# A change to a kernel

A Trainium2 kernel in raw Bass. Each change is traced through the code before it is run; then its result is given, and at the end why.

## The inputs

From the reference program:

~~~python
kernel_name = 'mk_audio_tower_d1_tok_audfeat512_r4_b3d935'
~~~

The reference program's inputs, by name, type and shape:

~~~text
x: float32 [64, 125, 64]
L0_tok_W: float32 [128, 320]
L0_tok_b: float32 [128]
L0_tok_gamma: float32 [128]
L0_tok_beta: float32 [128]
L0_attn_Wq: float32 [128, 128]
L0_attn_bq: float32 [128]
L0_attn_Wk: float32 [128, 128]
L0_attn_bk: float32 [128]
L0_attn_Wv: float32 [128, 128]
L0_attn_bv: float32 [128]
L0_attn_Wo: float32 [128, 128]
L0_attn_bo: float32 [128]
L0_ffn_Wr: float32 [128, 4]
L0_ffn_br: float32 [4]
L0_ffn_Wgate: float32 [4, 128, 4]
L0_ffn_bgate: float32 [4, 4]
L0_ffn_W1: float32 [16, 128, 512]
L0_ffn_W3: float32 [16, 128, 512]
L0_ffn_W2: float32 [16, 512, 128]
~~~

## The kernel

This version passes the check below. Parts that the changes do not touch are left out, as marked.

~~~python
from contextlib import ExitStack
import concourse.bass as bass
import numpy as np
from concourse import mybir
ALU = mybir.AluOpType
ACT = mybir.ActivationFunctionType
AX = mybir.AxisListType
F32 = mybir.dt.float32
F32R = mybir.dt.float32r
BF16 = mybir.dt.bfloat16
I32 = mybir.dt.int32
U32 = mybir.dt.uint32
BATCH, TIME, D_IN = 64, 125, 64
CONTEXT = 5
SEQ = TIME - (CONTEXT - 1)
N_TOK = BATCH * SEQ
D = 128
HEADS, DH = 8, 16
EPS = 1e-5
GROUPS, PER_GROUP = 4, 4
EXPERTS = GROUPS * PER_GROUP
PICKED = 4
HID = 512
HC = HID // 128
TOP_P = 0.9
P = 128
CHUNK_B = 4
CHUNKS = BATCH // CHUNK_B
CHUNK = CHUNK_B * SEQ
ROW_W = D
ROW_ID = D + EXPERTS
ROW = D + EXPERTS + 4
TILE = 512
SUB = TILE // P
CAP = N_TOK + TILE
TILES = (N_TOK * PICKED) // TILE + EXPERTS
LOGITS = GROUPS + EXPERTS
ROWS = 4
assert TILES % ROWS == 0
# ... lines 40 to 50 stand in the diff
def ds(at, n):
    return bass.ds(at, n)
def audio_tower(nc, x_t, conv_w, col_params, row_params, rope_tab, attn_w, route_w, expert_w, out):
    routed = nc.dram_tensor("routed", (EXPERTS * CAP + TILE, ROW), F32, kind="Internal").ap()
    with ExitStack() as ctx:
        def sb(name, shape, dt=F32):
            return ctx.enter_context(nc.sbuf_tensor(name, shape, dt))
        def sem(name):
            return ctx.enter_context(nc.semaphore(name))
# ... lines 60 to 77 left out
        xn_all = sb("xn_all", [P, BATCH * D])
        logits = sb("logits", [SEQ, BATCH, LOGITS])
# ... lines 80 to 89 left out
        xn = sb("xn", [SEQ, 2, D])
        xn2 = sb("xn2", [SEQ, 2, D])
        cm3 = sb("cm3", [P, 2, 3, SEQ])
        q_a = sb("q_a", [P, SEQ])
        q_b = sb("q_b", [P, SEQ])
# ... lines 95 to 101 stand in the diff
        rz = sb("rz", [SEQ, HEADS])
        att = sb("att", [SEQ, 2, HEADS, DH])
        less = sb("less", [SEQ, 160])
        pmax = sb("pmax", [SEQ, R * PROBS])
        first_p = sb("first_p", [SEQ, R * PROBS])
        second_p = sb("second_p", [SEQ, R * PROBS])
        part = sb("part", [SEQ, R * PROBS])
        ratio = sb("ratio", [SEQ, 2, R * PROBS])
        pairs = sb("pairs", [SEQ, R * PROBS, 4, 4])
        tie = sb("tie", [SEQ, 4, 4])
        rank = sb("rank", [SEQ, R * PROBS * 4])
        picks = sb("picks", [SEQ, 2, R, LOGITS])
# ... lines 114 to 123 stand in the diff
        place2 = flat[:, 128:384].rearrange("p (k b e) -> p k b e", k=2, e=EXPERTS)
        by_group = flat[:, 384:448].rearrange("p (k b g) -> p k b g", k=2, g=GROUPS)
        by_pick = flat[:, 448:576].rearrange("p (a k b g) -> p a k b g", a=2, k=2, g=GROUPS)
        slots_f = sb("slots_f", [SEQ, PICKED * R])
        slots = sb("slots", [SEQ, PICKED * R], U32)
        stage = sb("stage", [SEQ, R, ROW])
        tok_id = sb("tok_id", [SEQ, R])
# ... lines 131 to 161 left out
        scores_ps = bank("scores_ps", (P, 2, 512))
        pt_ps = bank("pt_ps", (P, 2, 512))
        proj_ps = bank("proj_ps")
        dve_ps = bank("dve_ps")
# ... lines 166 to 173 stand in the diff
        v_ps = proj_ps[0:SEQ, 3 * SEQ:3 * SEQ + D]
        h_tok_ps, wo_ps, logit_ps = dve_ps[0:SEQ, 0:D], dve_ps[0:SEQ, D:2 * D], dve_ps[0:SEQ, 2 * D:2 * D + LOGITS]
        o_cm_ps = o_ps[:, 0:2 * SEQ].rearrange("p (s i) -> p s i", s=2)
        o_tok_ps = o_ps[0:SEQ, 0:2 * D].rearrange("p (h e) -> p h e", e=32)
        w_in = sem("w_in")
        x_in = [sem(f"x_in{i}") for i in range(4)]
# ... lines 180 to 183 left out
        scores_done, scores_read, exp_done = sem("scores_done"), sem("scores_read"), sem("exp_done")
        otr_done, att_ready = sem("otr_done"), sem("att_ready")
        tr3_done, tr3_read = sem("tr3_done"), sem("tr3_read")
        pt_done, pt_read = sem("pt_done"), sem("pt_read")
        proj_done, proj_read = sem("proj_done"), sem("proj_read")
        pv_done, o_read = sem("pv_done"), sem("o_read")
        small_done, small_read = sem("small_done"), sem("small_read")
        mv_ready, ln_link, rstd_ready = sem("mv_ready"), sem("ln_link"), sem("rstd_ready")
        xn_ready, xn2_ready, row_ready = sem("xn_ready"), sem("xn2_ready"), sem("row_ready")
        stats1_done, h1_done, stats2_done, logits_done = sem("stats1_done"), sem("h1_done"), sem("stats2_done"), sem("logits_done")
        rz_done, shift1_done, shift2_done = sem("rz_done"), sem("shift1_done"), sem("shift2_done")
# ... lines 195 to 202 stand in the diff
        rows_in = [sem(f"rows_in{i}") for i in range(ROWS)]
        weights_in = [sem(f"weights_in{i}") for i in range(2)]
        x_done, x_read, gate_done, up_done, silu_done, hid_ready = (
            sem(n) for n in ("x_done", "x_read", "gate_done", "up_done", "silu_done", "hid_ready"))
        x_hi_done, w_hi_done, w_lo_done, hid_done, hid_hi_done = (
            sem(n) for n in ("x_hi_done", "w_hi_done", "w_lo_done", "hid_done", "hid_hi_done"))
# ... lines 209 to 215 stand in the diff
        def need(eng, s, b):
            if isinstance(b, int):
                if b < 0:
                    return
                b = min(b, BATCH - 1)
            eng.wait_ge(s, b + 1)
        def need_step(eng, s, n, first, last):
            if isinstance(n, int):
                if n < first:
# ... lines 225 to 242 stand in the diff
            with eng.Fori(1, TILES // ROWS - 1) as i:
                for u in range(ROWS):
# ... lines 245 to 298 left out
        def _(pool):
# ... lines 300 to 311 left out
            for half in range(2):
# ... lines 313 to 315 left out
                pool.wait_ge(consts, 7 + 2 * half)
                pool.affine_select(out=m, in_=m, compare_op=ALU.is_ge, fill=0.0, base=DH - 1,
                                   pattern=[[DH, 4]], channel_multiplier=-1).then_inc(consts, 1)
                pool.wait_ge(consts, 8 + 2 * half)
# ... lines 320 to 326 stand in the diff
            pool.iota(tok_id[:], pattern=[[SEQ, R]], base=0, channel_multiplier=1,
                      allow_small_or_imprecise_dtypes=True).then_inc(pool_link, 1)
            pool.iota(tile_no[:], pattern=[[1, TILES]], base=0, channel_multiplier=0,
                      allow_small_or_imprecise_dtypes=True).then_inc(pool_link, 1)
            pool.iota(expert_no[:], pattern=[[1, EXPERTS]], base=0, channel_multiplier=0,
                      allow_small_or_imprecise_dtypes=True).then_inc(pool_link, 1)
# ... lines 333 to 337 left out
            pool.iota(pad_rows[:, :, ROW_ID], pattern=[[1, SUB]], base=N_TOK, channel_multiplier=SUB,
                      allow_small_or_imprecise_dtypes=True).then_inc(pool_link, 1)
            pool.wait_ge(pool_link, 13)
            pool.affine_select(out=tie[:], in_=tie[:], compare_op=ALU.is_ge, fill=1e-37, base=0,
                               pattern=[[1, 4], [-1, 4]], channel_multiplier=0).then_inc(pool_link, 1)
            pool.wait_ge(pool_link, 14)
# ... lines 344 to 350 stand in the diff
            pool.wait_ge(tables, 1)
            pool.memset(marker[:], 0.0).then_inc(marked, 1)
            pool.dma_start(routed[EXPERTS * CAP:EXPERTS * CAP + TILE, :].rearrange("(p s) c -> p s c", s=SUB),
                           pad_rows[:]).then_inc(scattered, 16)
            pool.wait_ge(bn_var, 1)
# ... lines 356 to 362 stand in the diff
                    need_step(pool, mv_ready, n, LN_FIRST, LN_LAST)
                    pool.tensor_tensor(var_eps[:, u % 2, a:z], mv[:, u % 2, a:z, 1], eps_t[0:SEQ, a:z], ALU.add).then_inc(ln_link, 1)
                    need_step(pool, ln_link, n, LN_FIRST, LN_LAST)
                    pool.tensor_tensor(rstd[:, u % 2, a:z], var_eps[:, u % 2, a:z], minus_half[0:SEQ, a:z],
                                       ALU.pow).then_inc(rstd_ready, 1)
                if ok(n - 5):
                    need(pool, xn2_ready, n - 5)
                    pool.tensor_copy(xn_all[0:SEQ, ds((n - 5) * D, D)],
                                     xn2[:, (u - 5) % 2, :]).then_inc(row_ready, 1)
# ... lines 372 to 385 stand in the diff
                pool.wait_ge(y_rows_ready, t + 1)
                if since(t, 1):
# ... lines 388 to 409 left out
        def _(pe):
            pe.wait_ge(w_in, 16 * 7)
            for c in range(CHUNKS):
# ... lines 413 to 418 left out
                for i, rows in ((0, P), (2, P), (4, 64)):
                    src = conv_in[0:rows, c * CHUNK_B * TIME:(c + 1) * CHUNK_B * TIME].rearrange("p (b t) -> p b t", t=TIME)
                    mm = pe.matmul(conv_ps[c % 2][:, 0:CHUNK], conv_sb[0:rows, i // 2, :], src[:, :, i:i + SEQ],
                                   start=(i == 0), stop=(i == 4))
# ... lines 423 to 444 stand in the diff
                    x = cm3[:, (u - 1) % 2, 0, :]
                    pe.matmul(qT_ps, wq_sb, x, start=True, stop=True)
                    pe.matmul(qrT_ps, wqr_sb, x, start=True, stop=True)
                    pe.matmul(vT_ps, wv_sb, x, start=True, stop=True)
                    pe.matmul(v_ps, x, wv_sb, start=True, stop=True).then_inc(proj_done, 1)
                if ok(n - 2):
                    need(pe, pt_read, n - 2)
                    need(pe, att_ready, n - 3)
                    for h in range(HEADS):
                        g, s = h % 4, h // 4
                        mm = pe.matmul(o_cm_ps[32 * g:32 * g + 32, s, :], v_tok[:, (u - 2) % 4, h, :],
                                       probs_t[:, u % 2, h, :], start=True, stop=True)
                    mm.then_inc(pv_done, 1)
                if ok(n - 1):
                    need(pe, exp_done, n - 1)
                    need(pe, pt_read, n - 2)
                    for h in range(HEADS):
                        mm = pe.transpose(pt_ps[0:SEQ, h // 4, (h % 4) * SEQ:(h % 4 + 1) * SEQ],
                                          probs[:, (u - 1) % 2, h, :], ident[0:SEQ, 0:SEQ])
                    mm.then_inc(pt_done, 1)
                if ok(n - 2):
                    need(pe, o_read, n - 2)
# ... lines 467 to 479 stand in the diff
                todo = [ok(n + 4), ok(n - 4), ok(n - 6)]
                if any(todo):
                    need_step(pe, tr3_read, n - 1, TR3_FIRST, TR3_LAST)
# ... lines 483 to 488 stand in the diff
                    if todo[1]:
                        mm = pe.matmul(wo_ps, cm3[:, (u - 1) % 2, 1, :], wo_sb, start=True, stop=True)
# ... lines 491 to 497 stand in the diff
                pe.matmul(ps, w_h, x_l, start=False, stop=False)
                return pe.matmul(ps, w_l, x_h, start=False, stop=stop)
# ... lines 500 to 502 left out
            def x_transpose(t, u):
# ... lines 504 to 506 left out
                for s in range(SUB):
                    mm = pe.transpose(x_ps[:, s * P:(s + 1) * P], x_rows[:, u % ROWS, s, 0:D], ident[:])
# ... lines 509 to 547 left out
        def _(act):
            act.wait_ge(w_in, 16 * 7)
            for c in range(CHUNKS):
                act.wait_ge(conv_done, c + 1)
# ... lines 552 to 558 stand in the diff
                                         bias=bn[:, 5:6], scale=bn[:, 4:5]).then_inc(h_ready, 1)
                if ok(n - 2):
                    need(act, pv_done, n - 2)
                    need(act, otr_done, n - 4)
                    nc.scalar.activation(o_sb[:, u % 2, :, :], o_cm_ps, ACT.Copy).then_inc(o_read, 1)
                if ok(n - 1):
                    need(act, pt_done, n - 1)
                    need(act, pv_done, n - 3)
                    for half in range(2):
                        cp = nc.scalar.activation(probs_t[:, (u - 1) % 2, 4 * half:4 * half + 4, :],
                                                  pt_ps[0:SEQ, half, 0:4 * SEQ].rearrange("p (h s) -> p h s", s=SEQ),
# ... lines 570 to 577 stand in the diff
                    need(act, proj_done, n + 1)
                    need_step(act, small_done, n - 1, SMALL_FIRST, SMALL_LAST)
                    runs = [ks] if ks[-1] - ks[0] + 1 == len(ks) else [[k] for k in ks]
                    for r in runs:
                        a, z = r[0], r[-1] + 1
                        cp = nc.scalar.activation(cm3[:, u % 2, a:z, :],
# ... lines 584 to 597 stand in the diff
                    act.wait_ge(weights_in[u % 2], loads(t, u, 2))
# ... lines 599 to 601 left out
                nc.scalar.activation(w_hi[:, u % 2, r], w_raw[:, u % 2, r], ACT.Copy).then_inc(w_hi_done, 1)
# ... lines 603 to 636 left out
        def _(dve):
# ... lines 638 to 644 left out
            nc.vector.tensor_tensor(bn[:, 4:5], bn[:, 3:4], gamma_c, ALU.mult).then_inc(bn_link, 1)
            dve.wait_ge(bn_link, 1)
# ... lines 647 to 653 stand in the diff
                if has1 or has2 or has3:
# ... lines 655 to 657 left out
                if has2:
                    h1 = resid[:, ds(n - 5, 1), :].rearrange("p b d -> p (b d)")
                    nc.vector.scalar_tensor_tensor(out=h1, in0=wo_ps, scalar=shift1[:, ds(n - 5, 1)], in1=h1,
                                                   op0=ALU.add, op1=ALU.add).then_inc(h1_done, 1)
                    need(dve, h1_done, n - 5)
# ... lines 663 to 668 stand in the diff
                if has1:
                    need(dve, stats1_done, n + 3)
                need(dve, stats2_done, n - 5)
                if ok(n - 3):
                    nc.vector.reciprocal(rz[:], o_tok_ps[:, :, DH]).then_inc(rz_done, 1)
# ... lines 674 to 679 left out
                if ok(n - 3):
                    need(dve, rz_done, n - 3)
                    need_step(dve, tr3_done, n - 2, TR3_FIRST, TR3_LAST)
                    nc.vector.tensor_tensor(att[:, (u - 3) % 2, :, :], o_tok_ps[:, :, 0:DH],
                                            rz[:].unsqueeze(2).broadcast_to([SEQ, HEADS, DH]),
# ... lines 685 to 698 stand in the diff
                    sh = shift1[:, ds(n + 3, 1)]
                    nc.vector.scalar_tensor_tensor(out=sh, in0=mv[:, p, 0, 0:1], scalar=-1.0, in1=rstd[:, p, 0:1],
                                                   op0=ALU.mult, op1=ALU.mult)
                    nc.vector.tensor_scalar(rstd1[:, p:p + 1], rstd[:, p, 0:1], 1.0, None, ALU.add).then_inc(shift1_done, 1)
# ... lines 703 to 718 left out
                if ok(n + 2):
# ... lines 720 to 723 left out
                    nc.vector.scalar_tensor_tensor(out=q_b[:], in0=qrT_ps, scalar=bqr_c, in1=rope_sb[:, 1, :],
                                                   op0=ALU.add, op1=ALU.mult).then_inc(rope_link, 1)
                    nc.vector.scalar_tensor_tensor(out=v_heads[:, p, :, :],
                                                   in0=vT_ps.unsqueeze(1).broadcast_to([P, 4, SEQ]), scalar=bv_c,
                                                   in1=head_mask[:].unsqueeze(2).broadcast_to([P, 4, SEQ]),
                                                   op0=ALU.add, op1=ALU.mult)
                    nc.vector.tensor_tensor(v_tok[:, (u + 2) % 4, :, 0:DH], v_ps.rearrange("p (h e) -> p h e", e=DH),
# ... lines 731 to 819 stand in the diff
                count[0] += 1
                ins.then_inc(table_link, 1)
                dve.wait_ge(table_link, count[0])
            dve.wait_ge(stage_ready, ROUTES)
            nc.vector.tensor_copy(ends_i[:], next_row[:]).then_inc(ends_ready, 1)
# ... lines 825 to 891 left out
def lay_out(inputs):
# ... lines 893 to 895 left out
    angle = np.arange(SEQ, dtype=np.float32)[None, :] * np.tile(theta, 2 * HEADS)[:, None]
    sign = np.tile(np.repeat(np.array([-1.0, 1.0], np.float32), DH // 2), HEADS)[:, None]
    scale = np.float32(DH ** -0.5)
    gate, up = (a[k].reshape(EXPERTS, P, HC, P) for k in ("L0_ffn_W1", "L0_ffn_W3"))
    down = a["L0_ffn_W2"].reshape(EXPERTS, HC, P, D).transpose(0, 2, 1, 3)
    arrays = {
        "x_t": a["x"].reshape(BATCH * TIME, D_IN).T,
        "conv_w": a["L0_tok_W"].T,
# ... lines 904 to 910 stand in the diff
    }
    return {k: np.ascontiguousarray(v) for k, v in arrays.items()}
# ... lines 913 to 922 left out
~~~

## The check

Each version is built for the chip and then run in the instruction-level simulator with its race detector on. The run must end, and the outputs must be finite and agree with the reference within bounds. A version can fail by a data race, a semaphore race, a deadlock, NaN or inf, wrong values, a read of memory that it has not written, or a refusal by the build. The simulator fills memory that was never written with NaN and refuses most reads of bytes that still belong to an earlier tile.

## Change 1, to the kernel above

~~~diff
--- before.py
+++ after.py
@@ -40,11 +40,12 @@
 R = 8
 ROUTES = BATCH // R
 PROBS = 1 + GROUPS
-LOOP_FIRST = 8
-ROUTE_AT = 6
-ROUTE_LINKS = 28
-LOOPS = 6
-STEP_FIRST, STEP_END = -4, BATCH + R
+ROUTE_BASE = 2 * R - 1
+LOOP_GROUPS = (1, 5)
+STEP_FIRST, STEP_END = -4, ROUTE_BASE + R * (ROUTES + 1)
+EXP_AT, COUNT_AT, PLACE_AT = 1, 4, 5
+SCATTERS = PICKED * R
+PER_STEP = -(-SCATTERS // (R - 1))
 TR3_FIRST, TR3_LAST = -3, BATCH + 4
 SMALL_FIRST, SMALL_LAST = -4, BATCH + 5
 LN_FIRST, LN_LAST = -3, BATCH + 4
@@ -95,7 +96,7 @@
         q_cm = sb("q_cm", [P, 2, SEQ])
         v_heads = sb("v_heads", [P, 2, 4, SEQ])
         v_tok = sb("v_tok", [SEQ, 4, HEADS, 32])
-        row_max = sb("row_max", [SEQ, HEADS])
+        row_low = sb("row_low", [SEQ, 2, HEADS])
         probs = sb("probs", [SEQ, 2, HEADS, SEQ])
         probs_t = sb("probs_t", [SEQ, 2, HEADS, SEQ])
         o_sb = sb("o_sb", [P, 2, 2, SEQ])
@@ -114,10 +115,10 @@
         weigh = sb("weigh", [SEQ, 2, R, LOGITS])
         chosen = sb("chosen", [SEQ, R, LOGITS])
         sel = sb("sel", [SEQ, EXPERTS, R], BF16)
-        before = sb("before", [SEQ, P], BF16)
+        from_here = sb("from_here", [SEQ, P], BF16)
         ones_b = sb("ones_b", [SEQ, P], BF16)
-        no_carry = sb("no_carry", [P, EXPERTS, R])
-        total = sb("total", [P, EXPERTS, R])
+        no_carry = sb("no_carry", [SEQ, EXPERTS, R])
+        sel_upto = sb("sel_upto", [SEQ, EXPERTS, R], BF16)
         next_row = sb("next_row", [P, EXPERTS])
         flat = pairs[:].rearrange("p q i j -> p (q i j)")
         place = flat[:, 0:128].rearrange("p (b e) -> p b e", e=EXPERTS)
@@ -166,8 +167,9 @@
         act_ps = bank("act_ps")
         o_ps = bank("o_ps")
         conv_ps = [proj_ps, dve_ps]
-        prefix_ps = proj_ps[0:SEQ, 0:P].rearrange("p (e b) -> p e b", b=R)
-        total_ps = proj_ps[:, P:2 * P].rearrange("p (e b) -> p e b", b=R)
+        counts_at = 2 * D + LOGITS
+        count_ps = dve_ps[0:SEQ, counts_at:counts_at + EXPERTS * R].rearrange("p (e b) -> p e b", b=R)
+        total_ps = dve_ps[:, counts_at + EXPERTS * R:counts_at + EXPERTS * (R + 1)]
         gate_ps, up_ps = [scores_ps[:, i, :] for i in range(2)], [pt_ps[:, i, :] for i in range(2)]
         x_ps, y_ps, y_tok_ps = act_ps, [o_ps, proj_ps], dve_ps
         qT_ps, qrT_ps, vT_ps = (proj_ps[:, i * SEQ:(i + 1) * SEQ] for i in range(3))
@@ -195,8 +197,12 @@
         eps_set = sem("eps_set")
         tables, pool_link = sem("tables"), sem("pool_link")
         route_link = sem("route_link")
-        less_ready, exps_ready, sel_ready, prefix_done, prefix_read = (
-            sem(n) for n in ("less_ready", "exps_ready", "sel_ready", "prefix_done", "prefix_read"))
+        less_ready, exps_ready, sel_ready, counts_done, counts_read, place_ready = (
+            sem(n) for n in ("less_ready", "exps_ready", "sel_ready", "counts_done", "counts_read", "place_ready"))
+        pairs_ready, picks_ready, shares_ready, weigh_ready, by_group_ready, slots_ready = (
+            sem(n) for n in ("pairs_ready", "picks_ready", "shares_ready", "weigh_ready", "by_group_ready", "slots_ready"))
+        LINKS = {0: 1, 2: 3, 3: 4, 4: 7, 5: 2, 6: 1, 7: 1}
+        links_of = {v: sem(f"route_link{v}") for v in LINKS}
         stage_x, stage_ready, scattered = sem("stage_x"), sem("stage_ready"), sem("scattered")
         ends_ready, pads_in, table_ready, resid_out = sem("ends_ready"), sem("pads_in"), sem("table_ready"), sem("resid_out")
         table_link, hid_free = sem("table_link"), sem("hid_free")
@@ -209,7 +215,7 @@
         y_done, y_read, y_tok_done, w_link, w_link2, ids_ready, y_rows_ready, added, down_done = (
             sem(n) for n in ("y_done", "y_read", "y_tok_done", "w_link", "w_link2", "ids_ready", "y_rows_ready", "added",
                              "down_done"))
-        max_done, rope_link = sem("max_done"), sem("rope_link")
+        low_done, rope_link = sem("low_done"), sem("rope_link")
         marked = sem("marked")
         def ok(b):
             return not isinstance(b, int) or 0 <= b < BATCH
@@ -225,18 +231,21 @@
                     return
                 n = min(n, last)
             eng.wait_ge(s, n - first + 1)
+        def routed_group(g):
+            return not isinstance(g, int) or 0 <= g < ROUTES
         def steps(eng, step, route=None):
-            for n in range(STEP_FIRST, LOOP_FIRST):
-                step(n, n, (n - LOOP_FIRST) // R)
-            with eng.Fori(0, LOOPS) as g:
-                for u in range(R):
-                    step(g * R + (LOOP_FIRST + u), u, g)
-                    if u == ROUTE_AT and route is not None:
-                        route(g)
-            for n in range(LOOP_FIRST + LOOPS * R, STEP_END):
-                step(n, n, (n - LOOP_FIRST) // R)
-                if n % R == ROUTE_AT and route is not None:
-                    route((n - LOOP_FIRST) // R)
+            def run(n, u, g, v):
+                if not isinstance(n, int) or n < BATCH + R:
+                    step(n, u, g, v)
+                if route is not None:
+                    route(g, v)
+            for n in range(STEP_FIRST, ROUTE_BASE + R * LOOP_GROUPS[0]):
+                run(n, n, (n - ROUTE_BASE) // R, (n - ROUTE_BASE) % R)
+            with eng.Fori(*LOOP_GROUPS) as g:
+                for v in range(R):
+                    run(g * R + (ROUTE_BASE + v), ROUTE_BASE + v, g, v)
+            for n in range(ROUTE_BASE + R * LOOP_GROUPS[1], STEP_END):
+                run(n, n, (n - ROUTE_BASE) // R, (n - ROUTE_BASE) % R)
         def tiles(eng, tile):
             for t in range(ROWS):
                 tile(t, t)
@@ -320,7 +329,7 @@
             pool.memset(ones_e[:], 1.0).then_inc(pool_link, 1)
             pool.memset(pad_rows[:], 0.0).then_inc(pool_link, 1)
             pool.memset(tie[:], 0.0).then_inc(pool_link, 1)
-            pool.memset(before[:], 0.0).then_inc(pool_link, 1)
+            pool.memset(from_here[:], -1.0).then_inc(pool_link, 1)
             pool.memset(ones_b[:], 1.0).then_inc(pool_link, 1)
             pool.memset(no_carry[:], 1.0).then_inc(pool_link, 1)
             pool.memset(stage[:, :, ROW_ID + 1:ROW], 0.0).then_inc(pool_link, 1)
@@ -344,7 +353,7 @@
             pool.affine_select(out=tie[:], in_=tie[:], compare_op=ALU.not_equal, fill=1.0, base=0,
                                pattern=[[1, 4], [-1, 4]], channel_multiplier=0).then_inc(pool_link, 1)
             pool.wait_ge(pool_link, 15)
-            pool.affine_select(out=before[:], in_=before[:], compare_op=ALU.is_ge, fill=1.0, base=0,
+            pool.affine_select(out=from_here[:], in_=from_here[:], compare_op=ALU.is_ge, fill=0.0, base=0,
                                pattern=[[-1, P]], channel_multiplier=1).then_inc(pool_link, 1)
             pool.wait_ge(pool_link, 16)
             pool.memset(no_carry[:, :, 0:1], 0.0).then_inc(tables, 1)
@@ -356,7 +365,7 @@
             pool.tensor_scalar(bn[:, 2:3], bn[:, 1:2], EPS, None, ALU.add).then_inc(bn_rstd, 1)
             pool.wait_ge(bn_rstd, 1)
             pool.tensor_tensor(bn[:, 3:4], bn[:, 2:3], minus_half[:, 0:1], ALU.pow).then_inc(bn_rstd, 1)
-            def step(n, u, group):
+            def step(n, u, g, v):
                 ks = [k for k, b in ((0, n + 3), (1, n - 5)) if ok(b)]
                 if ks:
                     a, z = ks[0], ks[-1] + 1
@@ -372,14 +381,18 @@
             def mark(before):
                 pool.wait_ge(marked, before + 1)
                 pool.tensor_tensor(marker[:], eps_t[:, 0:1], eps_t[:, 0:1], ALU.add).then_inc(marked, 1)
-            def route(g):
-                pool.wait_ge(stage_ready, g + 1)
-                mark(g)
-                for b in range(R):
-                    for k in range(PICKED):
-                        pool.indirect_dma_start(
-                            out=routed, out_offset=bass.IndirectOffsetOnAxis(ap=slots[:, k * R + b:k * R + b + 1], axis=0),
-                            in_=stage[:, b, :], in_offset=None).then_inc(scattered, 16)
+            def scatter(g, first, end):
+                if first == 0:
+                    pool.wait_ge(stage_x, g + 1)
+                    pool.wait_ge(stage_ready, g + 1)
+                    mark(g)
+                for i in range(first, end):
+                    pool.indirect_dma_start(
+                        out=routed, out_offset=bass.IndirectOffsetOnAxis(ap=slots[:, i:i + 1], axis=0),
+                        in_=stage[:, i % R, :], in_offset=None).then_inc(scattered, 16)
+            def route(g, v):
+                if routed_group(g - 1) and v > 0:
+                    scatter(g - 1, (v - 1) * PER_STEP, min(v * PER_STEP, SCATTERS))
             steps(pool, step, route)
             pool.wait_ge(resid_out, 16 * (ROUTES + 1))
             def add_rows(t, u):
@@ -423,22 +436,20 @@
                 mm.then_inc(conv_done, 1)
             pe.wait_ge(conv_read, CHUNKS)
             pe.wait_ge(consts, 10)
-            def prefix(g):
+            def counts(g):
                 pe.wait_ge(sel_ready, g + 1)
-                pe.matmul(prefix_ps, before[:, 0:SEQ], sel[:], start=True, stop=True)
-                pe.matmul(total_ps, ones_b[:], sel[:], start=True, stop=True).then_inc(prefix_done, 1)
-                pe.wait_ge(prefix_read, g + 1)
-            def step(n, u, group):
+                pe.matmul(count_ps, ones_b[:, 0:SEQ], sel_upto[:], start=True, stop=False)
+                pe.matmul(count_ps, from_here[:, 0:SEQ], sel[:], start=False, stop=True)
+                pe.matmul(total_ps, ones_b[:], sel_upto[:, :, R - 1], start=True, stop=True).then_inc(counts_done, 1)
+            def step(n, u, g, v):
                 if ok(n):
                     need(pe, proj_read, n)
-                    need(pe, scores_read, n - 1)
+                    need(pe, exp_done, n - 1)
                     for half in range(2):
                         r = slice(64 * half, 64 * half + 64)
                         mm = pe.matmul(scores_ps[0:SEQ, half, 0:4 * SEQ], q_cm[r, u % 2, :],
                                        v_heads[r, u % 2, :, :], start=True, stop=True)
                     mm.then_inc(scores_done, 1)
-                if u % R == ROUTE_AT + 1 and not (isinstance(n, int) and n < LOOP_FIRST):
-                    prefix(group)
                 if ok(n + 2):
                     need_step(pe, tr3_read, n - 1, TR3_FIRST, TR3_LAST)
                     need(pe, proj_read, n + 1)
@@ -467,13 +478,13 @@
                     for s in range(2):
                         mm = pe.transpose(o_ps[0:SEQ, s * D:(s + 1) * D], o_sb[:, u % 2, s, :], ident[:])
                     mm.then_inc(otr_done, 1)
-                group = [(0, n + 3, xn_ready, xn[:, (u + 3) % 2, :]),
+                moved = [(0, n + 3, xn_ready, xn[:, (u + 3) % 2, :]),
                          (1, n - 3, att_ready, att[:, (u - 3) % 2, :, :].rearrange("p h e -> p (h e)")),
                          (2, n - 5, xn2_ready, xn2[:, (u - 5) % 2, :])]
-                group = [g for g in group if ok(g[1])]
-                if group:
+                moved = [m for m in moved if ok(m[1])]
+                if moved:
                     need_step(pe, tr3_read, n - 1, TR3_FIRST, TR3_LAST)
-                    for k, b, ready, src in group:
+                    for k, b, ready, src in moved:
                         need(pe, ready, b)
                         mm = pe.transpose(act_ps[:, k * SEQ:(k + 1) * SEQ], src, ident[0:SEQ, 0:SEQ])
                     mm.then_inc(tr3_done, 1)
@@ -483,6 +494,10 @@
                     need(pe, small_read, n + 3)
                     need(pe, h1_done, n - 5)
                     need(pe, logits_done, n - 7)
+                    if v == PLACE_AT and routed_group(g):
+                        pe.wait_ge(counts_read, g + 1)
+                    if v == COUNT_AT and routed_group(g):
+                        counts(g)
                     if todo[0]:
                         need(pe, h_ready, n + 4)
                         mm = pe.transpose(h_tok_ps, h_cm[:, u % 2, :], ident[:])
@@ -491,7 +506,11 @@
                     if todo[2]:
                         mm = pe.matmul(logit_ps, cm3[:, (u - 1) % 2, 2, :], route_sb[:], start=True, stop=True)
                     mm.then_inc(small_done, 1)
-            steps(pe, step)
+            def route(g, v):
+                if isinstance(g, int) and g == ROUTES - 1 and v == COUNT_AT:
+                    need(pe, logits_done, BATCH - 1)
+                    counts(g)
+            steps(pe, step, route)
             def product(ps, w, x, start, stop):
                 (w_h, w_l), (x_h, x_l) = w, x
                 pe.matmul(ps, w_h, x_h, start=start, stop=False)
@@ -552,7 +571,7 @@
                 nc.scalar.activation(y_all[:, c * CHUNK:(c + 1) * CHUNK], conv_ps[c % 2][:, 0:CHUNK], ACT.Relu,
                                      bias=conv_b).then_inc(conv_read, 1)
             act.wait_ge(bn_ready, 1)
-            def step(n, u, group):
+            def step(n, u, g, v):
                 if ok(n + 4):
                     need_step(act, small_done, n - 2, SMALL_FIRST, SMALL_LAST)
                     nc.scalar.activation(h_cm[:, u % 2, :], y_all[:, ds((n + 4) * SEQ, SEQ)], ACT.Identity,
@@ -570,8 +589,12 @@
                                                   ACT.Copy)
                     cp.then_inc(pt_read, 1)
                 if ok(n):
-                    need(act, scores_read, n)
-                    nc.scalar.activation(probs[:, u % 2, :, :], probs[:, u % 2, :, :], ACT.Exp).then_inc(exp_done, 1)
+                    need(act, low_done, n)
+                    need(act, pt_done, n - 2)
+                    for h in range(HEADS):
+                        ex = nc.scalar.activation(probs[:, u % 2, h, :], scores_ps[0:SEQ, h // 4, (h % 4) * SEQ:(h % 4 + 1) * SEQ],
+                                                  ACT.Exp, bias=row_low[:, u % 2, h:h + 1], scale=-1.0)
+                    ex.then_inc(exp_done, 1)
                 ks = [k for k, b in ((0, n + 3), (1, n - 3), (2, n - 5)) if ok(b)]
                 if ks:
                     need_step(act, tr3_done, n, TR3_FIRST, TR3_LAST)
@@ -584,14 +607,15 @@
                                                   act_ps[:, a * SEQ:z * SEQ].rearrange("p (k s) -> p k s", s=SEQ),
                                                   ACT.Copy)
                     cp.then_inc(tr3_read, 1)
-            def route(g):
-                act.wait_ge(row_ready, g * R + R)
-                act.wait_ge(scattered, g * (16 * PICKED * R) + 16)
-                act.wait_ge(tables, 1)
-                nc.scalar.activation(stage[:, :, 0:D], xn_all[0:SEQ, ds(g * (R * D), R * D)].rearrange("p (b d) -> p b d", d=D),
-                                     ACT.Copy).then_inc(stage_x, 1)
-                act.wait_ge(less_ready, g + 1)
-                nc.scalar.activation(less[:], less[:], ACT.Exp).then_inc(exps_ready, 1)
+            def route(g, v):
+                if v == 0 and routed_group(g - 1):
+                    act.wait_ge(row_ready, g * R)
+                    act.wait_ge(scattered, (g - 1) * (16 * SCATTERS) + 16)
+                    nc.scalar.activation(stage[:, :, 0:D], xn_all[0:SEQ, ds((g - 1) * (R * D), R * D)].rearrange("p (b d) -> p b d", d=D),
+                                         ACT.Copy).then_inc(stage_x, 1)
+                if v == EXP_AT and routed_group(g):
+                    act.wait_ge(less_ready, g + 1)
+                    nc.scalar.activation(less[:], less[:], ACT.Exp).then_inc(exps_ready, 1)
             steps(act, step, route)
             def weights_hi(t, u, q):
                 if q == 0:
@@ -647,7 +671,7 @@
             nc.vector.tensor_tensor(bn[:, 2:3], bn[:, 0:1], bn[:, 4:5], ALU.mult).then_inc(bn_link, 1)
             dve.wait_ge(bn_link, 2)
             nc.vector.tensor_tensor(bn[:, 5:6], beta_c, bn[:, 2:3], ALU.subtract).then_inc(bn_ready, 1)
-            def step(n, u, group):
+            def step(n, u, g, v):
                 p = u % 2
                 x, r2 = (u + 3) % 2, (u - 5) % 2
                 has1, has2, has3 = ok(n + 3), ok(n - 5), ok(n - 7)
@@ -663,6 +687,8 @@
                 if has3:
                     nc.vector.tensor_tensor(logits[:, ds(n - 7, 1), :].rearrange("p b l -> p (b l)"), logit_ps,
                                             route_b, ALU.add).then_inc(logits_done, 1)
+                if v == PLACE_AT and routed_group(g):
+                    read_counts(g)
                 if has2:
                     nc.vector.bn_stats(stat6[:, 1, :], h1).then_inc(stats2_done, 1)
                 need(dve, otr_done, n - 3)
@@ -685,14 +711,10 @@
                                             ALU.mult).then_inc(att_ready, 1)
                 if ok(n):
                     need(dve, scores_done, n)
-                    sc = scores_ps[0:SEQ, :, 0:4 * SEQ].rearrange("p a (h j) -> p a h j", j=SEQ)
-                    mx = row_max[:].rearrange("p (a h) -> p a h", a=2)
-                    nc.vector.tensor_reduce(mx, sc, AX.X, ALU.max).then_inc(max_done, 1)
-                    need(dve, max_done, n)
-                    need(dve, pt_done, n - 2)
-                    nc.vector.tensor_tensor(probs[:, p, :, :].rearrange("p (a h) j -> p a h j", a=2), sc,
-                                            mx.unsqueeze(3).broadcast_to([SEQ, 2, 4, SEQ]),
-                                            ALU.subtract).then_inc(scores_read, 1)
+                    need(dve, exp_done, n - 2)
+                    nc.vector.tensor_reduce(row_low[:, p, :].rearrange("p (a h) -> p a h", a=2),
+                                            scores_ps[0:SEQ, :, 0:4 * SEQ].rearrange("p a (h j) -> p a h j", j=SEQ), AX.X,
+                                            ALU.min).then_inc(low_done, 1)
                 if has1 or has2:
                     need_step(dve, rstd_ready, n, LN_FIRST, LN_LAST)
                 if has1:
@@ -731,89 +753,110 @@
                                             bv_row.rearrange("p (h e) -> p h e", e=DH), ALU.add)
                     need(dve, rope_link, n + 2)
                     nc.vector.tensor_tensor(q_cm[:, p, :], q_a[:], q_b[:], ALU.add).then_inc(proj_read, 1)
-            links = sem("route_step")
-            def route(g):
-                at = [0]
+            def over(x, n=4):
+                return x.unsqueeze(2).broadcast_to([SEQ, R * PROBS, n])
+            prob = less[:].rearrange("p (q i) -> p q i", i=4)
+            def read_counts(g):
+                dve.wait_ge(counts_done, g + 1)
+                nc.vector.tensor_tensor(place.rearrange("p b e -> p e b"), count_ps,
+                                        next_row[0:SEQ, :].unsqueeze(2).broadcast_to([SEQ, EXPERTS, R]), ALU.add).then_inc(place_ready, 1)
+                dve.wait_ge(place_ready, g + 1)
+                nc.vector.tensor_tensor(next_row[:], next_row[:], total_ps, ALU.add).then_inc(counts_read, 1)
+            def route(g, v):
+                if v == 0 and routed_group(g - 1):
+                    to_stage(g - 1)
+                if not routed_group(g) or v not in LINKS:
+                    return
+                links, at = links_of[v], [0]
+                steps_links = LINKS[v]
                 def link(ins):
                     at[0] += 1
                     ins.then_inc(links, 1)
-                    dve.wait_ge(links, g * ROUTE_LINKS + at[0])
-                lg = logits[:, ds(g * R, R), :].rearrange("p b (q i) -> p (b q) i", i=4)
-                prob = less[:].rearrange("p (q i) -> p q i", i=4)
-                def over(x, n=4):
-                    return x.unsqueeze(2).broadcast_to([SEQ, R * PROBS, n])
-                dve.wait_ge(logits_done, g * R + R)
-                link(nc.vector.tensor_reduce(pmax[:], lg, AX.X, ALU.max))
-                nc.vector.tensor_tensor(prob, lg, over(pmax[:]), ALU.subtract).then_inc(less_ready, 1)
-                dve.wait_ge(exps_ready, g + 1)
-                link(nc.vector.tensor_reduce(part[:], prob, AX.X, ALU.add))
-                link(nc.vector.reciprocal(first_p[:], part[:]))
-                link(nc.vector.tensor_tensor(prob, prob, over(first_p[:]), ALU.mult))
-                q4 = [SEQ, R * PROBS, 4, 4]
-                link(nc.vector.tensor_tensor(pairs[:], prob.unsqueeze(2).broadcast_to(q4), prob.unsqueeze(3).broadcast_to(q4),
-                                             ALU.subtract))
-                link(nc.vector.tensor_tensor(pairs[:].rearrange("p q i j -> p q (i j)"), pairs[:].rearrange("p q i j -> p q (i j)"),
-                                             tie[:].rearrange("p i j -> p (i j)").unsqueeze(1).broadcast_to([SEQ, R * PROBS, 16]),
-                                             ALU.is_ge))
-                link(nc.vector.tensor_reduce(rank[:].rearrange("p (q i) -> p q i", i=4), pairs[:], AX.X, ALU.add))
-                nc.vector.tensor_scalar(picks[:, 0, :, :].rearrange("p b l -> p (b l)"), rank[:], 0.0, None, ALU.is_equal)
-                nc.vector.tensor_scalar(picks[:, 1, :, :].rearrange("p b l -> p (b l)"), rank[:], 1.0, None, ALU.is_equal)
-                link(nc.vector.tensor_scalar(chosen[:].rearrange("p b l -> p (b l)"), rank[:], 2.0, None, ALU.is_lt))
-                ch_g = chosen[:, :, 0:GROUPS]
-                ch_e = chosen[:, :, GROUPS:].rearrange("p b (g e) -> p b g e", e=PER_GROUP)
-                nc.vector.tensor_tensor(sel[:].rearrange("p (g e) b -> p g e b", e=PER_GROUP),
-                                        ch_e.rearrange("p b g e -> p g e b"),
-                                        ch_g.rearrange("p b g -> p g b").unsqueeze(2).broadcast_to([SEQ, GROUPS, PER_GROUP, R]),
-                                        ALU.mult).then_inc(sel_ready, 1)
-                flat = weigh[:, 0, :, :].rearrange("p b l -> p (b l)")
-                link(nc.vector.tensor_tensor(flat, less[:], picks[:, 1, :, :].rearrange("p b l -> p (b l)"), ALU.mult))
-                link(nc.vector.tensor_reduce(second_p[:], flat.rearrange("p (q i) -> p q i", i=4), AX.X, ALU.add))
-                link(nc.vector.tensor_tensor(part[:], first_p[:], second_p[:], ALU.add))
-                link(nc.vector.tensor_scalar(part[:], part[:], TOP_P, None, ALU.is_le))
-                link(nc.vector.tensor_tensor(second_p[:], second_p[:], part[:], ALU.mult))
-                link(nc.vector.tensor_tensor(part[:], first_p[:], second_p[:], ALU.add))
-                link(nc.vector.tensor_scalar(part[:], part[:], 1e-9, None, ALU.add))
-                link(nc.vector.reciprocal(pmax[:], part[:]))
-                nc.vector.tensor_tensor(ratio[:, 0, :], first_p[:], pmax[:], ALU.mult)
-                link(nc.vector.tensor_tensor(ratio[:, 1, :], second_p[:], pmax[:], ALU.mult))
-                half = ratio[:].rearrange("p k (b q) -> p k b q", q=PROBS)[:, :, :, 0]
-                link(nc.vector.tensor_scalar(half, half, GROUPS ** -0.5, None, ALU.mult))
-                for k in range(2):
-                    last = nc.vector.tensor_tensor(weigh[:, k, :, :].rearrange("p b (q i) -> p (b q) i", i=4),
-                                                   picks[:, k, :, :].rearrange("p b (q i) -> p (b q) i", i=4),
-                                                   over(ratio[:, k, :]), ALU.mult)
-                link(last)
-                link(nc.vector.tensor_tensor(weigh[:, 0, :, :], weigh[:, 0, :, :], weigh[:, 1, :, :], ALU.add))
-                dve.wait_ge(stage_x, g + 1)
+                    dve.wait_ge(links, g * steps_links + at[0])
+                flat_picks = [picks[:, k, :, :].rearrange("p b l -> p (b l)") for k in range(2)]
+                if v == 0:
+                    lg = logits[:, ds(g * R, R), :].rearrange("p b (q i) -> p (b q) i", i=4)
+                    dve.wait_ge(logits_done, g * R + R)
+                    link(nc.vector.tensor_reduce(pmax[:], lg, AX.X, ALU.max))
+                    nc.vector.tensor_tensor(prob, lg, over(pmax[:]), ALU.subtract).then_inc(less_ready, 1)
+                if v == 2:
+                    dve.wait_ge(exps_ready, g + 1)
+                    link(nc.vector.tensor_reduce(part[:], prob, AX.X, ALU.add))
+                    link(nc.vector.reciprocal(first_p[:], part[:]))
+                    link(nc.vector.tensor_tensor(prob, prob, over(first_p[:]), ALU.mult))
+                    q4 = [SEQ, R * PROBS, 4, 4]
+                    nc.vector.tensor_tensor(pairs[:], prob.unsqueeze(2).broadcast_to(q4), prob.unsqueeze(3).broadcast_to(q4),
+                                            ALU.subtract).then_inc(pairs_ready, 1)
+                if v == 3:
+                    dve.wait_ge(pairs_ready, g + 1)
+                    flat_pairs = pairs[:].rearrange("p q i j -> p q (i j)")
+                    link(nc.vector.tensor_tensor(flat_pairs, flat_pairs,
+                                                 tie[:].rearrange("p i j -> p (i j)").unsqueeze(1).broadcast_to([SEQ, R * PROBS, 16]),
+                                                 ALU.is_ge))
+                    link(nc.vector.tensor_reduce(rank[:].rearrange("p (q i) -> p q i", i=4), pairs[:], AX.X, ALU.add))
+                    nc.vector.tensor_scalar(flat_picks[0], rank[:], 0.0, None, ALU.is_equal)
+                    nc.vector.tensor_scalar(flat_picks[1], rank[:], 1.0, None, ALU.is_equal).then_inc(picks_ready, 1)
+                    link(nc.vector.tensor_scalar(chosen[:].rearrange("p b l -> p (b l)"), rank[:], 2.0, None, ALU.is_lt))
+                    ch_g = chosen[:, :, 0:GROUPS]
+                    ch_e = chosen[:, :, GROUPS:].rearrange("p b (g e) -> p b g e", e=PER_GROUP)
+                    link(nc.vector.tensor_tensor(sel[:].rearrange("p (g e) b -> p g e b", e=PER_GROUP),
+                                                 ch_e.rearrange("p b g e -> p g e b"),
+                                                 ch_g.rearrange("p b g -> p g b").unsqueeze(2).broadcast_to([SEQ, GROUPS, PER_GROUP, R]),
+                                                 ALU.mult))
+                    nc.vector.tensor_tensor_scan(sel_upto[:].rearrange("p e b -> p (e b)"), no_carry[:].rearrange("p e b -> p (e b)"),
+                                                 sel[:].rearrange("p e b -> p (e b)"), 0.0, ALU.mult, ALU.add).then_inc(sel_ready, 1)
+                if v == 4:
+                    dve.wait_ge(picks_ready, g + 1)
+                    flat = weigh[:, 0, :, :].rearrange("p b l -> p (b l)")
+                    link(nc.vector.tensor_tensor(flat, less[:], flat_picks[1], ALU.mult))
+                    link(nc.vector.tensor_reduce(second_p[:], flat.rearrange("p (q i) -> p q i", i=4), AX.X, ALU.add))
+                    link(nc.vector.tensor_tensor(part[:], first_p[:], second_p[:], ALU.add))
+                    link(nc.vector.tensor_scalar(part[:], part[:], TOP_P, None, ALU.is_le))
+                    link(nc.vector.tensor_tensor(second_p[:], second_p[:], part[:], ALU.mult))
+                    link(nc.vector.tensor_tensor(part[:], first_p[:], second_p[:], ALU.add))
+                    link(nc.vector.tensor_scalar(part[:], part[:], 1e-9, None, ALU.add))
+                    nc.vector.reciprocal(pmax[:], part[:]).then_inc(shares_ready, 1)
+                if v == 5:
+                    dve.wait_ge(shares_ready, g + 1)
+                    nc.vector.tensor_tensor(ratio[:, 0, :], first_p[:], pmax[:], ALU.mult)
+                    link(nc.vector.tensor_tensor(ratio[:, 1, :], second_p[:], pmax[:], ALU.mult))
+                    of_groups = ratio[:].rearrange("p k (b q) -> p k b q", q=PROBS)[:, :, :, 0]
+                    link(nc.vector.tensor_scalar(of_groups, of_groups, GROUPS ** -0.5, None, ALU.mult))
+                    for k in range(2):
+                        last = nc.vector.tensor_tensor(weigh[:, k, :, :].rearrange("p b (q i) -> p (b q) i", i=4),
+                                                       picks[:, k, :, :].rearrange("p b (q i) -> p (b q) i", i=4),
+                                                       over(ratio[:, k, :]), ALU.mult)
+                    last.then_inc(weigh_ready, 1)
+                if v == 6:
+                    dve.wait_ge(weigh_ready, g + 1)
+                    nc.vector.tensor_tensor(weigh[:, 0, :, :], weigh[:, 0, :, :], weigh[:, 1, :, :], ALU.add)
+                    dve.wait_ge(counts_read, g + 1)
+                    link(nc.vector.tensor_tensor(place2, picks[:, :, :, GROUPS:],
+                                                 place.unsqueeze(1).broadcast_to([SEQ, 2, R, EXPERTS]), ALU.mult))
+                    nc.vector.tensor_reduce(by_group.rearrange("p k b g -> p (k b g)"),
+                                            place2.rearrange("p k b (g e) -> p (k b g) e", e=PER_GROUP), AX.X,
+                                            ALU.add).then_inc(by_group_ready, 1)
+                if v == 7:
+                    dve.wait_ge(by_group_ready, g + 1)
+                    for gp in range(2):
+                        last = nc.vector.tensor_tensor(by_pick[:, gp, :, :, :], by_group,
+                                                       picks[:, gp, :, 0:GROUPS].unsqueeze(1).broadcast_to([SEQ, 2, R, GROUPS]), ALU.mult)
+                    link(last)
+                    nc.vector.tensor_reduce(slots_f[:], by_pick.rearrange("p a k b g -> p (a k b) g"), AX.X,
+                                            ALU.add).then_inc(slots_ready, 1)
+                assert at[0] == steps_links, (v, at)
+            def to_stage(g):
+                dve.wait_ge(slots_ready, g + 1)
+                dve.wait_ge(tables, 1)
+                dve.wait_ge(scattered, g * (16 * SCATTERS) + 16)
                 nc.vector.tensor_tensor(stage[:, :, ROW_W:ROW_ID].rearrange("p b (g e) -> p b g e", e=PER_GROUP),
                                         weigh[:, 0, :, GROUPS:].rearrange("p b (g e) -> p b g e", e=PER_GROUP),
                                         weigh[:, 0, :, 0:GROUPS].unsqueeze(3).broadcast_to([SEQ, R, GROUPS, PER_GROUP]),
                                         ALU.mult)
                 nc.vector.tensor_copy(stage[:, :, ROW_ID], tok_id[:])
-                link(nc.vector.tensor_scalar(tok_id[:], tok_id[:], float(R * SEQ), None, ALU.add))
-                dve.wait_ge(prefix_done, g + 1)
-                link(nc.vector.tensor_tensor_scan(total[:].rearrange("p e b -> p (e b)"), no_carry[:].rearrange("p e b -> p (e b)"),
-                                                  total_ps.rearrange("p e b -> p (e b)"), 0.0, ALU.mult, ALU.add))
-                pl = place[:].rearrange("p b e -> p e b")
-                link(nc.vector.tensor_tensor(pl, prefix_ps, total[0:SEQ, :, :], ALU.add))
-                link(nc.vector.tensor_tensor(pl, pl, total_ps[0:SEQ], ALU.subtract))
-                last = nc.vector.tensor_tensor(place[:], place[:], next_row[0:SEQ, :].unsqueeze(1).broadcast_to([SEQ, R, EXPERTS]),
-                                               ALU.add)
-                last.then_inc(prefix_read, 1)
-                dve.wait_ge(prefix_read, g + 1)
-                nc.vector.tensor_tensor(next_row[:], next_row[:], total[:, :, R - 1], ALU.add)
-                link(nc.vector.tensor_tensor(place2[:], picks[:, :, :, GROUPS:],
-                                             place[:].unsqueeze(1).broadcast_to([SEQ, 2, R, EXPERTS]), ALU.mult))
-                link(nc.vector.tensor_reduce(by_group[:].rearrange("p k b g -> p (k b g)"),
-                                             place2[:].rearrange("p k b (g e) -> p (k b g) e", e=PER_GROUP), AX.X, ALU.add))
-                for gp in range(2):
-                    last = nc.vector.tensor_tensor(by_pick[:, gp, :, :, :], by_group[:],
-                                                   picks[:, gp, :, 0:GROUPS].unsqueeze(1).broadcast_to([SEQ, 2, R, GROUPS]), ALU.mult)
-                link(last)
-                link(nc.vector.tensor_reduce(slots_f[:], by_pick[:].rearrange("p a k b g -> p (a k b) g"), AX.X, ALU.add))
-                dve.wait_ge(scattered, g * (16 * PICKED * R) + 16)
                 nc.vector.tensor_copy(slots[:], slots_f[:]).then_inc(stage_ready, 1)
-                assert at[0] == ROUTE_LINKS, at
+                dve.wait_ge(stage_ready, g + 1)
+                nc.vector.tensor_scalar(tok_id[:], tok_id[:], float(R * SEQ), None, ALU.add)
             steps(dve, step, route)
             count = [0]
             def link(ins):
@@ -904,7 +947,7 @@
         "col_params": np.stack([a["L0_tok_b"], a["L0_tok_gamma"], a["L0_tok_beta"], a["L0_attn_bq"],
                                 a["L0_attn_bq"][perm], a["L0_attn_bv"]], axis=1),
         "row_params": np.concatenate([a["L0_attn_bv"], a["L0_attn_bo"], a["L0_ffn_br"], a["L0_ffn_bgate"].reshape(-1)]),
-        "rope_tab": np.stack([np.cos(angle) * scale, np.sin(angle) * sign * scale]).astype(np.float32),
+        "rope_tab": np.stack([-np.cos(angle) * scale, -np.sin(angle) * sign * scale]).astype(np.float32),
         "attn_w": np.stack([a["L0_attn_Wq"], a["L0_attn_Wq"][:, perm], a["L0_attn_Wv"], a["L0_attn_Wo"]]),
         "route_w": np.concatenate([a["L0_ffn_Wr"], a["L0_ffn_Wgate"].transpose(1, 0, 2).reshape(D, EXPERTS)], axis=1),
         "expert_w": np.stack([gate, up, down], axis=3).reshape(EXPERTS, P, 3 * HID),
~~~

### Trace

1. Hunks in order.
- Constants: `ROUTE_BASE = 15`, `LOOP_GROUPS = (1, 5)`, `STEP_END = 15 + 8*9 = 87`, `SCATTERS = 32`, `PER_STEP = 5`.
- SBUF: `row_max` becomes `row_low` with two slots; `before` becomes `from_here`; `total` goes; `sel_upto` is new; `no_carry` shrinks to SEQ partitions.
- PSUM: counts move from `proj_ps` to `dve_ps` (`count_ps`, `total_ps`).
- Semaphores: `counts_done`, `counts_read`, `place_ready`, `low_done`, per-step `links_of`, and hand-over semaphores between route parts.
- `steps`: `run` calls `step` only under a condition, and `route` at every step.
- Pool: new constants, and scatters spread over v = 1..7.
- PE: `counts` sits inside `step`, with an extra `route` for the last group.
- ACT: Exp reads `scores_ps` directly; staging and the route Exp are split over v.
- DVE: min-reduce, `read_counts` inside `step`, routing split over v = 0..7, and `to_stage`.
- Host: `rope_tab` is negated.

2. Step ranges. The straight part is n = -4..22. The loop has g = 1..4, so n = 23..54, with `u = ROUTE_BASE + v` = 15..22. n - u = 8g, so parities and the mod 4 slots agree. The tail is n = 55..86. Group 7 has n = 71..78, group 8 has n = 79..86. `step` runs only for `n < BATCH + R` = 72, so group 7 gets `step` at v = 0 (n = 71) only, and route-only steps afterwards.

3. Are the logits ready at v = 0? Group g needs `logits_done >= 8g + 8`, whose last increment is at n - 7 = 8g + 7, so n = 8g + 14, one step before v = 0. For g = 7 that is n = 70. Closed.

4. Negated scores. With both tables negated, `q_cm` gives -s. `ALU.min` gives -max(s). The activation computes `func(scale*in + bias)`, as the Trainium skill's ScalarE page states, so the result is exp(s - max(s)). For `row_low` slot p, DVE waits `exp_done, n - 2` before overwriting; ACT waits `low_done, n`. `probs` is overwritten only after `pt_done, n - 2`. PE overwrites `scores_ps` only after `exp_done, n - 1`, which also covers the DVE read. Is there a bank collision between the DVE read and the ACT read? `need(act, low_done, n)` separates them. Closed.

5. PSUM placement. `counts_at` = 256 + 20 = 276; `count_ps` is 276..403 and `total_ps` is 404..419, inside 512 fp32. The first count matmul has `start=True`, the second accumulates, and only then does the total's start clear the bits. The PSUM page says that clearing leaves data alone, so `count_ps` survives. Later `h_tok_ps`, `wo_ps` and `logit_ps` matmuls use other columns. Closed for values.

6. Does PE write `dve_ps` while DVE reads the counts? At v = 4 PE issues counts and then the small matmuls. At v = 5 PE stops at `pe.wait_ge(counts_read, g + 1)` before its small matmuls. DVE at v = 5 reads the small results of the previous PE step (`wo_ps` for n - 5, written as n - 4 one step earlier; `logit_ps` likewise), then calls `read_counts`. PE's v = 4 small matmuls precede that, and nothing circular appears. Closed for groups whose steps run.

7. Count arithmetic. `ones * sel_upto` sums the inclusive prefix over all tokens in the column. `from_here` starts at -1 and is kept where row - column >= 0, so it subtracts sel for tokens at or after the output token in batch b. What remains is the earlier batches plus the earlier tokens of b, the wanted position. `total_ps` takes `sel_upto[:, :, R - 1]`, the group's total. The values are small integers at most 8 in BF16, and exact. Closed.

8. Links per v: v0 has 1; v2 has 3; v3 has is_ge, rank, chosen, sel = 4; v4 has 7; v5 has 2; v6 has 1; v7 has 1. All match `LINKS`, so the assert holds. The scan reads `sel` after its link, and `pairs` is waited through `pairs_ready`. `place` aliases `pairs`, but it is written at v5 and last used at v7, before the next `pairs` at v2.

9. Scatters. v = 1..6 issue 5 each, v = 7 issues 30..31: total 32. Pool waits `stage_x` and `stage_ready` first. `to_stage(g)` and ACT's staging wait `scattered >= 512g + 16`, which is the pads plus all previous scatters, a full total. `slots` is therefore not overwritten early. For staging of group g - 1 at v = 0, `row_ready >= 8g` covers its rows, since at n = 8g + 15 Pool has copied up to row 8g + 10. Closed.

10. The last group on PE. n for g = 7, v = 4 is 75, so `step(75)` is skipped. The added PE `route` handles it: `if isinstance(g, int) and g == ROUTES - 1 and v == COUNT_AT:` waits `logits_done` 64 and calls `counts(7)`. `sel_ready` reaches 8 from DVE's v = 3 route (n = 74). So `counts_done` reaches 8.

11. The last group on DVE. Who calls `read_counts(7)`? The only call is in `step`: `if v == PLACE_AT and routed_group(g): read_counts(g)`. For g = 7, v = 5, n = 15 + 56 + 5 = 76. `run` tests `n < BATCH + R`, 76 < 72 is false, and `step` is not called. DVE's `route` at v = 5 computes ratios and weights only. It has no counterpart to PE's last-group branch.

12. Could an omitted line supply it? The name is new in this change, so unchanged left-out lines cannot call it, and the DVE `route` stands complete in the hunk. The increments of `counts_read` come solely from the final instruction of `read_counts`: group 0 at n = 20, groups 1..4 in the loop (n = 28, 36, 44, 52), group 5 at n = 60, group 6 at n = 68. That is 7.

13. Consequence. At n = 77 (g = 7, v = 6) DVE executes `dve.wait_ge(counts_read, g + 1)`, a wait for 8 against a final value of 7. DVE stops there. `slots_ready` stays 7, `to_stage(7)` never runs, `stage_ready` stays 7, and Pool halts in `scatter(7, ...)` at `stage_ready` 8 with no way to release DVE. No other engine increments `counts_read`.

14. Remaining places. `scores_read` is still declared but no longer incremented in printed code; whether left-out lines wait on it is not shown. Memory growth is small. The BF16 scan output is a two-byte SBUF write on DVE; nothing printed forbids it.

15. Forecast: the earlier groups are ordered as traced, and no race or value fault was found in them. The missing `read_counts(7)` is certain on every schedule, so the run should stop with DVE waiting for `counts_read` 8. A build refusal of the BF16 scan is the lesser alternative.

Verdict before the run: it deadlocks (chance of passing: 3 in 100).

### Result

The version deadlocked.

~~~text
DeadlockException: Deadlock detected!
simulate(): machine quiescent with 26 timeline(s) still parked — deadlock:
  core 0 I-2248: parked on SemWait { wait: SyncWait { sync_type: semaphore, id: 148, ant_name: Some("sel_ready"), wait_mode: sem_ge_imm, wait_value: Some(4), wait_reg: None }, receive_overhead_ns: 29 }
  core 0 I-5110: parked on SemWait { wait: SyncWait { sync_type: semaphore, id: 125, ant_name: Some("pv_done"), wait_mode: sem_ge_imm, wait_value: Some(3), wait_reg: None }, receive_overhead_ns: 4 }
  core 0 I-6846: parked on SemWait { wait: SyncWait { sync_type: semaphore, id: 127, ant_name: Some("small_done"), wait_mode: sem_ge_imm, wait_value: Some(8), wait_reg: None }, receive_overhead_ns: 7 }
  core 0 I-821: parked on SemWait { wait: SyncWait { sync_type: semaphore, id: 129, ant_name: Some("mv_ready"), wait_mode: sem_ge_imm, wait_value: Some(8), wait_reg: None }, receive_overhead_ns: 35 }
[cut]
~~~

## Trying a fix

The printed part of the cut message shows a wait for `sel_ready` 4, in `counts(3)`. In PE's `step`, `g, s = h % 4, h // 4` overwrites the new parameter `g`, leaving 3. At n = 3, `ok(1)` runs that loop, v = (3 - 15) % 8 = 4, and `routed_group(3)` holds, though the true group is -2. DVE stops at `small_done` 8, Pool at `mv_ready` 8, and ACT at `pv_done` 3, all in n = 4. Renaming that loop variable keeps the group for both of PE's tests; its output slices are unchanged.

Steps 11 to 13 found a separate fault, not yet reached: `counts_read` ends at 7. DVE's `route` needs a `read_counts(7)` call at `PLACE_AT`, matching PE's last-group branch, if `step` stays off after n = 71.

~~~diff
--- before.py
+++ after.py
@@ -463,6 +463,6 @@
                     need(pe, att_ready, n - 3)
                     for h in range(HEADS):
-                        g, s = h % 4, h // 4
-                        mm = pe.matmul(o_cm_ps[32 * g:32 * g + 32, s, :], v_tok[:, (u - 2) % 4, h, :],
+                        q, s = h % 4, h // 4
+                        mm = pe.matmul(o_cm_ps[32 * q:32 * q + 32, s, :], v_tok[:, (u - 2) % 4, h, :],
                                        probs_t[:, u % 2, h, :], start=True, stop=True)
                     mm.then_inc(pv_done, 1)
@@ -766,4 +766,6 @@
                 if v == 0 and routed_group(g - 1):
                     to_stage(g - 1)
+                if isinstance(g, int) and g == ROUTES - 1 and v == PLACE_AT:
+                    read_counts(g)
                 if not routed_group(g) or v not in LINKS:
                     return
~~~

PE then counts groups 0 to 6 at their own v = 4, and its added branch counts group 7. DVE reads group 7 at n = 76, so `counts_read` reaches 8 before the wait at n = 77. No space or link count changes. The remaining risk is a fault hidden past n = 3, such as a left-out wait on `scores_read` or a race in the split routing; the printed orderings make a pass likely. Chance of passing: 83 in 100.

The patched version passed the check.

The run confirms that both hunks together suffice for this check, which covers no chip run; neither hunk ran alone. The patch cures both faults, adds no order among the other groups and gives up no part of the change. That DVE's `small_done` 8 lies in n = 4 rests on left-out lines 655 to 657, and so is only likely. PE's `step` could instead rename its parameter.

## Why change 1 failed

The rule comes from the code: a semaphore wait needs an increment that can happen without it. Before the change `step` took `group`, and `prefix(group)` ran before any line of the body rebound that name; the new tests of `g` come after the head loop. The Trainium skill's page on debugging hangs names unsatisfiable waits as a cause, so a chip would be expected to hang too.

The trace in hindsight. The outcome was forecast rightly, but from a fault that this run did not reach. Steps 11 to 13 found a real second deadlock, which the patched version also repairs.

Step 6, "nothing circular appears": the first counts call is `counts(3)` at n = 3, which closes a circle. Step 6's "Closed for groups whose steps run" and step 15's "the earlier groups are ordered as traced" fall with it. Step 15, "the run should stop with DVE waiting for `counts_read` 8", and step 13, "DVE stops there": DVE never reaches n = 77 in this run. Step 10, "So `counts_done` reaches 8", and step 12's total of 7 for `counts_read` do not hold in this version: PE stops before any `counts_done` increment, so both semaphores stay at 0. The section on the fix says that `counts_read` ends at 7; that would hold only with the first hunk alone. Step 10's `sel_ready` 8 and step 13's 7 for `slots_ready` and `stage_ready` do not hold either: all three stay at 0, and Pool stops at `mv_ready` 8, not in `scatter(7, ...)`.

Step 8, `place` "last used at v7": its last read is at v = 6; v = 7 uses `by_group` and `by_pick`. Step 14, "Memory growth is small": the printed SBUF tensors shrink by 224 bytes a partition (512 less for `total`, 256 more for `sel_upto`, 32 more for `row_low`).

The passing run settles step 14's doubts about the BF16 scan and `scores_read` for this check only.

To carry over. When a change adds or renames a parameter of a long step function, look for every existing assignment to that name in the body before its new uses, and compute its value at the first step where the guarded call fires.
